# A change to a kernel

A Trainium2 kernel in raw Bass. Each change is traced through the code before it is run; then its result is given, and at the end why.

## The inputs

From the reference program:

~~~python
kernel_name = 'mk_sandwich_d2_jaxref_r8_b6bcf8'
~~~

The reference program's inputs, by name, type and shape:

~~~text
L0_attn_x: float32 [32, 256, 128]
L0_attn_W_q: float32 [64, 128]
L0_attn_W_k: float32 [64, 128]
L0_attn_W_v: float32 [1024, 128]
L0_attn_W_nudge: float32 [16, 4, 4]
L0_attn_chamber_bonus: float32 [16, 16]
L0_attn_W_out: float32 [128, 1024]
L0_attn_simple_roots: float32 [4, 4]
L0_ffn_w1_w: float32 [512, 128]
L0_ffn_w1_s: float32 [512]
L0_ffn_w2_w: float32 [512, 128]
L0_ffn_w2_s: float32 [512]
L0_ffn_h1_w: float32 [512, 512]
L0_ffn_h1_s: float32 [512]
L0_ffn_h2_w: float32 [512, 512]
L0_ffn_h2_s: float32 [512]
L0_ffn_w3_w: float32 [128, 512]
L0_ffn_w3_s: float32 [128]
L1_attn_Wi: float32 [128, 128]
L1_attn_bi: float32 [128]
L1_attn_Wh: float32 [128, 128]
L1_attn_bh: float32 [128]
L1_ffn_gate_w: float32 [128, 32]
L1_ffn_shared_gate_w: float32 [128, 256]
L1_ffn_shared_up_w: float32 [128, 256]
L1_ffn_shared_down_w: float32 [256, 128]
L1_ffn_routed_gate_w: float32 [32, 128, 256]
L1_ffn_routed_up_w: float32 [32, 128, 256]
L1_ffn_routed_down_w: float32 [32, 256, 128]
~~~

## The kernel

This version passes the check below. Parts that the changes do not touch are left out, as marked.

~~~python
from contextlib import ExitStack
import concourse.bass as bass
from concourse import mybir
F32 = mybir.dt.float32
F32R = mybir.dt.float32r
BF16 = mybir.dt.bfloat16
I32 = mybir.dt.int32
ALU = mybir.AluOpType
ACT = mybir.ActivationFunctionType
AX = mybir.AxisListType
P = 128
B, T, D = 32, 256, 128
HEADS, DH, DV = 16, 4, 64
# ... lines 14 to 18 left out
EPS = 1e-5
# ... lines 20 to 24 left out
HID = 512
HC = HID // P
CHUNK = 512
CT = CHUNK // P
E = 32
# ... lines 30 to 32 left out
SLOTS = NT + E
PAIRS = SLOTS // 2
OFF = P.bit_length() - 1
XS, SHARED, THIRD, ROW_ID, OWNER = 0, D, 2 * D, 3 * D, 3 * D + 1
ROW = 3 * D + 2
FILL = 4
SLOT_RING = 6
def wait(eng, sem, value):
    if isinstance(value, int) and value <= 0:
        return
    eng.wait_ge(sem, value)
def wait_apart(eng, sem, value, done):
    if not isinstance(value, int):
        value = eng.snap(eng.to_reg(value))
        eng.wait_ge(done, 1)
    wait(eng, sem, value)
def clear(nc, sems):
    with nc.Block() as block:
        @block.gpsimd
        def _(pool):
            for sem in sems:
                pool.sem_clear(sem)
def mixing_weights(nc, ctx, early):
    def sb(name, shape, dt=F32):
        return ctx.enter_context(nc.sbuf_tensor(name, shape, dt))
    mix = {"ident": sb("ident2", [P, P]), "before": sb("before", [P, P], BF16), "ones": sb("ones", [P, P], BF16),
           "pow_half": sb("pow_half2", [P, CT]), "rev": sb("rev", [P, E]),
# ... lines 60 to 66 stand in the diff
        mix[name] = [early.enter_context(nc.sbuf_tensor(f"{name}_{n}", [P, HC, HID], F32R)) for n in ("high", "low")]
    return mix
def attention_layer(nc, x, w_qk, w_v, w_rot, w_out, bonus0, bonus_step, x1_d, mix, mix_d, room, row_buf, sorted_d):
    with ExitStack() as ctx:
        def sb(name, shape, dt=F32):
            return ctx.enter_context(nc.sbuf_tensor(name, shape, dt))
        def ps(name, shape, dt=F32):
            return ctx.enter_context(nc.psum_tensor(name, shape, dt))
        def sem(name):
            return ctx.enter_context(nc.semaphore(name))
        SPAN = TT * HEADS * DV
        ident = sb("ident", [P, P])
        ident_b = sb("ident_b", [P, P], BF16)
        wqk = sb("wqk", [P, 2 * HEADS * DH])
        wv = sb("wv", [P, HEADS * DV])
        wrot = sb("wrot", [P, P])
        wout = sb("wout", [P, HEADS * DV // P, D])
        bon0 = sb("bon0", [P, HEADS, 8])
        bond = sb("bond", [P, HEADS, 8])
        pick = sb("pick", [P, GROUPS, AUG])
        high_row = sb("high_row", [P, HEADS])
# ... lines 88 to 90 left out
        pow_half = sb("pow_half", [P, 2, TT])
# ... lines 92 to 141 left out
        xnT_part = [[sb(f"xnT{k}_{i}", [P, T], F32R) for i in ("high", "low")] for k in range(2)]
# ... lines 143 to 184 left out
        def _(sp):
# ... lines 186 to 191 left out
            def mixing():
                for dst, src in ((whole["w1"], mix_d["w1"]), (whole["w2"], mix_d["w2"]),
                                 (whole["h1"], mix_d["h1"].rearrange("(c p) n -> p c n", p=P)),
                                 (whole["h2"], mix_d["h2"].rearrange("(c p) n -> p c n", p=P)),
                                 (mix["w3"][:], mix_d["w3"].rearrange("(c p) n -> p c n", p=P)),
                                 (mix["wi"][:], mix_d["wi"]), (mix["wh"][:], mix_d["wh"]),
                                 (mix["gate"][:], mix_d["gate"]), (mix["sc"][:], mix_d["scales"]),
                                 (mix["rb"][:], mix_d["rnn_bias"]),
                                 (mix["w3s"][:], mix_d["w3_s"].to_broadcast([P, D]))):
# ... lines 201 to 229 left out
        def _(pool):
            def const(ins):
                const.n += 1
                ins.then_inc(s["const"], 1)
                pool.wait_ge(s["const"], const.n)
# ... lines 235 to 238 left out
            const(pool.memset(pow_half[:], -0.5))
            const(pool.tensor_copy(ident_b[:], ident[:]))
            def late_constants():
# ... lines 242 to 258 left out
                pool.memset(row_buf[:, :, ROW_ID:ROW_ID + 1], 1.0).then_inc(s["blank"], 1)
                pool.wait_ge(s["w"], 96)
                const(pool.tensor_tensor(bond[:], bond[:], bon0[:], ALU.subtract))
# ... lines 262 to 268 left out
            def split(value, part, name, n):
# ... lines 270 to 272 left out
                for k in range(3):
                    pool.tensor_scalar(parts[k], v, 1.0, 0.0, ALU.mult, ALU.add).then_inc(s[name], 1)
                    c += 1
                    if k < 2:
                        wait_apart(pool, s[name], STEPS_K * n + c, s["const"])
                        pool.tensor_tensor(rest[k + (2 if name == "qsplit" else 0)][:], v, parts[k],
                                           ALU.subtract).then_inc(s[name], 1)
# ... lines 280 to 282 left out
            def rstd(y, m):
# ... lines 284 to 289 left out
                pool.tensor_scalar(ve_ya[:, h], mv_ya[:, h, :, 1], 1.0, EPS, ALU.mult, ALU.add).then_inc(s["ve"], 1)
                wait_apart(pool, s["ve"], n + 1, s["const"])
                pool.tensor_tensor(rstd_ya[:, h], ve_ya[:, h], pow_half[:, h], ALU.pow).then_inc(s["rstd"], 1)
            def bonus(n, between):
# ... lines 294 to 307 left out
                for r in range(1, 4):
# ... lines 309 to 312 left out
                    did(pool.tensor_tensor(t, pair[:, :, :, 1], pair[:, :, :, 0], ALU.subtract))
# ... lines 314 to 319 left out
            def split_weight(name, k):
                high, low = (part[:, k] for part in mix[name])
# ... lines 322 to 324 left out
                pool.tensor_tensor(low, whole[name][:, k], high.bitcast(F32), ALU.subtract)\
                    .then_inc(s["mix_split_g"], 1)
            def mixing_constants():
                pool.tensor_copy(mix["ident"][:], ident[:])
                pool.memset(mix["ones"][:], 1.0).then_inc(s["mix_const"], 1)
                pool.wait_ge(s["mix_const"], 1)
                pool.affine_select(out=mix["before"][:], in_=mix["ones"][:], compare_op=ALU.is_gt, fill=0.0, base=0,
                                   pattern=[[1, P]], channel_multiplier=-1)
                pool.memset(mix["pow_half"][:], -0.5)
                pool.iota(mix["rev"][:], pattern=[[-1, E]], base=E, channel_multiplier=0,
                          allow_small_or_imprecise_dtypes=True)
                pool.memset(mix["state"][:], 0.0)
                pool.tensor_tensor(mix["bias"][:], mix["rb"][:, 0:1], mix["rb"][:, 1:2], ALU.add)
                pool.tensor_scalar(mix["sc_half"][:], mix["sc"][:, 0, :], 0.5, 0.0, ALU.mult, ALU.add)\
                    .then_inc(s["mix_const"], 1)
                pool.wait_ge(s["mix_const"], 2)
                pool.tensor_tensor(mix["sc_prod"][:], mix["sc_half"][:], mix["sc"][:, 1, :], ALU.mult)
# ... lines 342 to 390 left out
        def _(pe):
# ... lines 392 to 471 left out
            def turn_operands(aug, name, f):
                wait(pe, s[name + "aug"], f + 1)
                for g in range(GROUPS):
                    for i in range(TT):
                        o = (g * TT + i) * P
                        mm = pe.transpose(turned_b[:, o:o + P],
                                          aug[:, i * HEADS + GH * g:i * HEADS + GH * (g + 1), :]
                                          .rearrange("p h c -> p (h c)"), ident_b[:])
                mm.then_inc(s[f"p_{name}aT"], 1)
            def step(b, f, n, m, z, y, par):
                scores(b, par, 0)
                if n is not None:
                    wait(pe, s["xn"], n + 1)
                    wait(pe, s["qraw"], n)
                    for i in range(TT):
                        mm = pe.transpose(front[:, i * P:(i + 1) * P], xn[:, i, :], ident[:])
                    mm.then_inc(s["p_xnT"], 1)
# ... lines 489 to 495 left out
                if n is not None:
# ... lines 497 to 499 left out
                    for i in range(TT):
                        mm = pe.matmul(front[:, T + i * P:T + (i + 1) * P], xnT[par][:, i * P:(i + 1) * P], wqk[:],
                                       start=True, stop=True)
                    mm.then_inc(s["p_qk"], 1)
# ... lines 504 to 509 left out
                if f is not None:
                    wait(pe, s["bon"], BON * (f + 1))
                    wait(pe, s["qaT"], f)
                    for i in range(TT):
                        mm = pe.matmul(turned[0:HEADS, i * P:(i + 1) * P], k5[:, i, :, DH], ident[:],
                                       start=True, stop=True)
                    mm.then_inc(s["p_bonT"], 1)
# ... lines 517 to 522 left out
                if n is not None:
                    wait(pe, s["qkn"], n + 1)
                    for i in range(TT):
                        mm = pe.transpose(front[:, i * P:(i + 1) * P], qkn[:, i].rearrange("p h c -> p (h c)"),
                                          ident[:])
                    mm.then_inc(s["p_qkT"], 1)
                if f is not None:
                    wait(pe, s["cmax"], f + 1)
                    for i in range(TT):
                        mm = pe.matmul(turned[:, T + i * HEADS:T + (i + 1) * HEADS], cmax[:, i * P:(i + 1) * P],
                                       ident[0:HEADS, 0:HEADS], start=True, stop=True)
                    mm.then_inc(s["p_cmax"], 1)
# ... lines 535 to 538 left out
                if n is not None:
                    wait(pe, s["qkT"], n + 1)
                    for i in range(TT):
                        mm = pe.matmul(front[:, T + i * P:T + (i + 1) * P], qkT[:, i * P:(i + 1) * P], wrot[:],
                                       start=True, stop=True)
                    mm.then_inc(s["p_rot"], 1)
# ... lines 545 to 554 left out
        def _(act):
# ... lines 556 to 629 left out
        def _(dve):
            def stats(src, stat, half, name, n):
                for i in range(TT):
                    m = dve.bn_stats(stat[:, i, :], src[:, i * D:(i + 1) * D])
                m.then_inc(s["stat_" + name], 1)
                wait_apart(dve, s["stat_" + name], n + 1, s["const"])
                for i in range(TT):
                    dve.bn_aggr(mv_ya[:, half, i, :], stat[:, i, :]).then_inc(s["mv_" + name], 1)
            def rsqrt(ssg, r, nt, nu, name, n, half):
# ... lines 639 to 643 left out
                did(dve.tensor_scalar(r[0][:].bitcast(I32), ssg[:].bitcast(I32), -0.5, float(MAGIC),
                                      ALU.mult, ALU.add))
                for k in range(3):
                    w = half if k == 2 else 0.5
# ... lines 648 to 652 left out
            def constants():
# ... lines 654 to 656 left out
                dve.tensor_tensor(wv_part[1][:], wv[:], wv_part[0][:].bitcast(F32),
                                  ALU.subtract).then_inc(s["wv_split"], 1)
                dve.wait_ge(s["const"], N_CONST)
                dve.tensor_tensor(back_row[:], high_row[:], low_row[:], ALU.subtract).then_inc(s["back_row"], 1)
# ... lines 661 to 685 left out
            pieces = [(whole[n], mix[n][0][:], mix[n][1][:]) for n in ("w1", "w2")] + \
                     [(whole["h1"][:, k], mix["h1"][0][:, k], mix["h1"][1][:, k]) for k in range(HC)]
            def split_weight(n):
# ... lines 689 to 692 left out
                dve.tensor_tensor(low, w, high.bitcast(F32), ALU.subtract).then_inc(s["mix_split_v"], 1)
            def step(b, f, n, m, z, y, par):
# ... lines 695 to 748 left out
                if n is not None:
                    wait(dve, s["xnT_high"], n + 1)
                    wait(dve, s["p_v"], 4 * (n - 1))
                    dve.tensor_tensor(xnT_part[par][1][:], xnT[par][:], xnT_part[par][0][:].bitcast(F32),
                                      ALU.subtract).then_inc(s["xnT_low"], 1)
# ... lines 754 to 772 left out
                if y is not None:
                    wait(dve, s["rstd"], y + 6)
                    for i in range(TT):
                        mm = dve.tensor_scalar(yn[:, i, :], y_sb[:, i * D:(i + 1) * D], mv_ya[:, 0, i, 0:1],
                                               rstd_ya[:, 0, i:i + 1], ALU.subtract, ALU.mult)
                    mm.then_inc(s["yn"], 1)
# ... lines 779 to 781 left out
                    dve.tensor_tensor(x1[:], yn[:], xr[:], ALU.add).then_inc(s["x1"], 1)
                if m is not None:
                    wait(dve, s["rstd"], m + 1)
                    wait(dve, s["p_xnT"], m)
                    for i in range(TT):
                        mm = dve.tensor_scalar(xn[:, i, :], xa[:, i, :], mv_ya[:, 1, i, 0:1],
                                               rstd_ya[:, 1, i:i + 1], ALU.subtract, ALU.mult)
                    mm.then_inc(s["xn"], 1)
            rounds(dve, step)
NC = B * T // CHUNK
STEPS = CHUNK // B
def part(t, i, n):
    return t[:, i * n:(i + 1) * n] if isinstance(i, int) else t[:, bass.ds(i * n, n)]
def mixing_experts(nc, early, x1_d, mix, wgu, row_buf, sorted_d, gate_up, down, sh_gate_up, sh_down, out):
    with ExitStack() as ctx:
        def sb(name, shape, dt=F32):
            return early.enter_context(nc.sbuf_tensor(name, shape, dt))
        def ps(name, shape, dt=F32):
            return ctx.enter_context(nc.psum_tensor(name, shape, dt))
        def sem(name):
            return ctx.enter_context(nc.semaphore(name))
# ... lines 803 to 809 stand in the diff
        x1c = sb("x1c", [P, CT, D])
        xn2 = sb("xn2", [P, CT, D])
        xn2T_part = [sb(f"xn2T_{n}", [P, CHUNK], F32R) for n in ("high", "low")]
        th = [sb(f"th{i}", [P, CHUNK]) for i in range(2)]
        hidden = wgu[:, E // 2:E // 2 + 3 * HC, :].rearrange("p (i c) n -> p i c n", i=3)
        hT = [hidden[:, i] for i in range(3)]
        x1v = sb("x1v", [P, CT, D])
        hs = sb("hs", [P, CT, D])
        y = sb("y", [P, CT, D])
        x2 = [sb(f"x2{i}", [P, CT, D]) for i in range(2)]
        xn3 = sb("xn3", [P, CT, D])
        xn3T = sb("xn3T", [P, CHUNK])
        xn4 = sb("xn4", [P, CT, D])
        stat = {n: sb("bstat_" + n, [P, CT, 6]) for n in "fyxhe"}
        mv = {n: sb("bmv_" + n, [P, CT, 2]) for n in "fyxhe"}
        ve = {n: sb("bve_" + n, [P, CT]) for n in "fyxhe"}
        rs = {n: sb("brs_" + n, [P, CT]) for n in "fyxhe"}
        top = sb("top", [P, CT])
        is_top = sb("is_top", [P, CT, E])
        rtop = sb("rtop", [P, CT, E])
        first = sb("first", [P, CT])
        tanh_top = sb("tanh_top", [P, CT])
        gate_val = sb("gate_val", [P, CT])
        pre = sb("pre", [P, CT, E])
        over = sb("over", [P, CT, E])
        full_i = sb("full_i", [P, E], I32)
        tiles_i = sb("tiles_i", [P, E], I32)
        added, total, behind, fresh, by, moved = (sb(n, [P, E]) for n in ("added", "total_p", "behind", "fresh", "by",
                                                                          "moved"))
        ones_e = sb("ones_e", [P, E])
        pages = [{n: sb(f"{n}{i}", [P, 1 if n == "next" else E]) for n in ("counts", "pages", "shift", "next", "base",
                                                                          "room")} for i in range(2)]
        pos = sb("pos", [P, CT])
        pos_i = [sb(f"pos_i{i}", [P, CT], I32) for i in range(2)]
# ... lines 844 to 846 left out
        sd = sb("sd", [P, IC, D])
        shid = sb("shid", [P, IC, CHUNK])
        xn4T = sb("xn4T", [P, CHUNK])
        onehot = sb("onehot", [P, CT, E], BF16)
        main = [ps(f"main{i}", [P, CHUNK]) for i in range(4)]
        yp = ps("yp", [P, CHUNK])
        turn = ps("turn", [P, CHUNK])
        xi = ps("xi", [P, CHUNK])
        route = ps("route", [P, CHUNK])
        early.close()
        def late(name, shape, dt=F32):
            return ctx.enter_context(nc.sbuf_tensor(name, shape, dt))
        xg = [late(f"xg{i}", [P, 2, ROW]) for i in range(SLOT_RING)]
        xgT, act_g, hid_g, hid_gT = ([late(f"{n}{i}", [P, I]) for i in range(2)] for n in ("xgT", "act_g", "hid_g",
                                                                                        "hid_gT"))
        ysum = [late(f"ysum{i}", [P, 2, D]) for i in range(2)]
        spare = 4 * HC * HID - SLOT_RING * 2 * ROW - 10 * I
        late("spare", [P, spare])
        wd = late("wd", [P, E, IC, D])
        res = [late(f"res{i}", [P, 2, D]) for i in range(SLOT_RING)]
        idx = [late(f"idx{i}", [P, 2], I32) for i in range(SLOT_RING)]
        slot_stat = late("slot_stat", [P, 2, 6])
        slot_mv = [late(f"slot_mv{i}", [P, 2, 2]) for i in range(2)]
        slot_ve = late("slot_ve", [P, 2])
        slot_rs = [late(f"slot_rs{i}", [P, 2]) for i in range(2)]
        names = ("const", "xc0", "xc1", "p_xn2T", "xn2", "xn2T", "xn2T_low",
                 "h1_high", "h1_low", "h2_low", "p_a", "p_g", "tanh", "ag", "h1", "p_h1", "p_h2", "h2", "h3",
                 "p_y", "y", "yn", "x2", "xn3", "p_xn3T", "xn3T", "p_xi", "p_step", "step", "p_state",
                 "hs", "xv", "hn", "x3",
                 "xn4", "p_xn4T", "xn4T", "p_logit", "top", "is_top", "rtop", "first", "onehot",
                 "tanh_top", "gate_val", "xs", "p_rank", "page", "pos",
                 "wsh", "wgu", "wd", "p_sg", "p_su", "stanh", "sag", "shid", "p_sd", "sh_out", "rows", "placed0",
                 "placed1", "p_xgT", "xgT", "p_gu", "act_g", "hid_g", "p_hT", "hid_gT", "p_yg", "idx", "ysum",
                 "slot_stat", "slot_mv", "slot_ve", "slot_rs", "slot_yn", "res")
        s = {name: sem("b_" + name) for name in names}
        for n in "fyxhe":
            for k in ("stat", "mv", "ve", "rs"):
                s[k + n] = sem(f"b_{k}_{n}")
        for r in range(SLOT_RING):
            s[f"xg{r}"] = sem(f"b_xg{r}")
            s[f"out{r}"] = sem(f"b_out{r}")
        N_CONST = 15
        PAGE = 20
        ctx.callback(clear, nc, list(s.values()))
        block = ctx.enter_context(nc.Block())
        def rounds(eng, step):
            def row(k, par):
                return [v if not isinstance(v, int) or 0 <= v < NC else None for v in
                        (k, k - 1, k - 2, k - 3, k - 4, k - 5)] + [par]
            for k in range(8):
                step(*row(k, k % 2))
            with eng.Fori(0, (NC - 8) // 2) as i:
                for par in range(2):
                    step(*row(2 * i + (8 + par), par))
            for k in range(NC, NC + 5):
                step(*row(k, k % 2))
        x1_rows = x1_d.rearrange("(c k u) b d -> c (u b) k d", k=CT, u=P // B)
        sorted_t = sorted_d.rearrange("(j k p) d -> j p k d", k=2, p=P)
        out_rows = out.rearrange("b t d -> (b t) d")
        def ring(r, g, d):
            return (r + d) % SLOT_RING, g + (r + d) // SLOT_RING
        def inside(j):
            return not isinstance(j, int) or 0 <= j < PAIRS
        def slot_rounds(eng, step):
            for m in range(-1, SLOT_RING):
                step(m, m % SLOT_RING, m // SLOT_RING)
            turns = PAIRS // SLOT_RING - 2
# ... lines 914 to 920 stand in the diff
                t = 2 * m + i
                if isinstance(t, int):
                    yield t, i, 0 <= t < SLOTS, 1 <= t <= SLOTS, 2 <= t <= SLOTS + 1
                else:
                    yield t, i, True, True, True
        def chunk_of(ap, c):
            return ap[c] if isinstance(c, int) else ap[bass.ds(c, 1)].rearrange("o p k d -> p (o k) d")
        @block.sync
        def _(sp):
            def gate_up_weights(e):
                sp.dma_start(wgu[:, e:e + 8, :], gate_up[e:e + 8].rearrange("e d i -> d e i")).then_inc(s["wgu"], 16)
            def step(p, a, c, v, h, q, par):
                if p is not None:
                    wait(sp, s["xn2"], p)
                    sp.dma_start(x1c[:], chunk_of(x1_rows, p)).then_inc(s[f"xc{par}"], 16)
                if v is not None:
                    wait(sp, s["x2"], v)
                    sp.dma_start(x1v[:], chunk_of(x1_rows, v)).then_inc(s["xv"], 16)
                if isinstance(p, int) and p == 1:
                    sp.dma_start(sgu[:], sh_gate_up).then_inc(s["wsh"], 16)
                    sp.dma_start(sd[:], sh_down.rearrange("(c p) d -> p c d", p=P)).then_inc(s["wsh"], 16)
                if isinstance(p, int) and 4 <= p < 6:
                    gate_up_weights(8 * (p - 4))
                if isinstance(v, int) and v == NC - 1:
                    sp.wait_ge(s["p_y"], NC)
                    gate_up_weights(E // 2)
                    gate_up_weights(E // 2 + 8)
                    for e in range(0, E, 8):
# ... lines 949 to 951 left out
            def load(j, r):
                sp.dma_start(xg[r][:], chunk_of(sorted_t, j)).then_inc(s[f"xg{r}"], 16)
# ... lines 954 to 956 left out
                load(j, j)
            def slots(m, r, g):
                if not isinstance(m, int) or 0 <= m < PAIRS - 4:
                    wait(sp, s["res"], m - 1)
                    load(m + 4, (r + 4) % SLOT_RING)
            slot_rounds(sp, slots)
            for r in range(SLOT_RING):
                sp.wait_ge(s[f"out{r}"], 32 * PAIRS // SLOT_RING)
        @block.gpsimd
        def _(pool):
            def const(ins):
                const.n += 1
                ins.then_inc(s["const"], 1)
                pool.wait_ge(s["const"], const.n)
            const.n = 0
            const(pool.memset(first_mark[:], 0.0))
            for name in ("counts", "pages", "shift", "next", "base", "room"):
                const(pool.memset(pages[0][name][:], 0.0))
            const(pool.memset(ones_e[:], 1.0))
            const(pool.iota(rid[:], pattern=[[P // B, CT]], base=0, channel_multiplier=T,
                            allow_small_or_imprecise_dtypes=True))
# ... lines 978 to 984 stand in the diff
                    if m == 0:
                        wait_apart(pool, s["p_h2"], HC * c, s["const"])
                    pool.tensor_tensor(hT_part[1][1][:, m, :], hT[1][:, m, :],
                                       hT_part[1][0][:, m, :].bitcast(F32), ALU.subtract).then_inc(s["h2_low"], 1)
            def rstd(n, c):
                wait_apart(pool, s["mv" + n], CT * (c + 1), s["const"])
                pool.tensor_scalar(ve[n][:], mv[n][:, :, 1], 1.0, EPS, ALU.mult, ALU.add).then_inc(s["ve" + n], 1)
                wait_apart(pool, s["ve" + n], c + 1, s["const"])
                pool.tensor_tensor(rs[n][:], ve[n][:], pow_half[:], ALU.pow).then_inc(s["rs" + n], 1)
            def step(p, a, c, v, h, q, par):
                if v is not None:
                    rstd("y", v)
                low_part(c, 0)
                if v is not None:
                    rstd("x", v)
                low_part(c, 1)
                low_part(c, 2)
                low_part(c, 3)
                if h is not None:
                    rstd("h", h)
                    rstd("e", h)
                if p is not None:
                    rstd("f", p)
                if q is not None:
                    wait_apart(pool, s["pos"], q + 1, s["const"])
                    wait_apart(pool, s["rows"], q + 1, s["const"])
                    wait_apart(pool, s["sh_out"], q + 1, s["const"])
                    for k in range(CT):
                        pool.indirect_dma_start(out=sorted_d[:, :], out_offset=bass.IndirectOffsetOnAxis(
                            ap=pos_i[par][:, k:k + 1], axis=0), in_=row_buf[1 - par][:, k, :], in_offset=None)\
# ... lines 1015 to 1031 stand in the diff
                            ap=idx[k][:, n:n + 1], axis=0), in_=res[k][:, n, :], in_offset=None,
                            bounds_check=B * T - 1, oob_is_err=False).then_inc(s[f"out{k}"], 16)
            slot_rounds(pool, slots)
        @block.tensor
        def _(pe):
            def turn4(src, name):
                for k in range(CT):
                    m = pe.transpose(turn[:, k * P:(k + 1) * P], src[:, k], ident[:])
                m.then_inc(s[name], 1)
            def rnn_step(r, t):
                wait(pe, s["step"], STEPS * r + t)
                o = t * B
                prev = (t - 1) % STEPS * B
                pe.matmul(xi[:, o:o + B], wh_sb[:], state[:, prev:prev + B], start=False, stop=(t == STEPS - 1),
                          skip_group_check=True).then_inc(s["p_step"], 1)
            pe.wait_ge(s["const"], N_CONST)
            def step(p, a, c, v, h, q, par):
                slots = iter(range(STEPS))
                def rnn(n=1):
                    if v is not None:
                        for _ in range(n):
                            t = next(slots, None)
                            if t is not None:
                                rnn_step(v, t)
                def layer(w, src, first, m):
# ... lines 1057 to 1069 left out
                    for k in range(HC):
                        if m == 0:
                            wait(pe, s["h1_low" if first else "h2_low"], HC * c + k + 1)
                        mm = pe.matmul(main[m % 2][:, :], w[0][:, k, m * P:(m + 1) * P], src[1][:, k, :],
                                       start=False, stop=(k == HC - 1))
                    mm.then_inc(s["p_h1" if first else "p_h2"], 1)
# ... lines 1076 to 1092 left out
                if q is not None:
                    wait(pe, s["pos"], q)
                    wait(pe, s["xn4T"], q + 1)
                    for k in range(CT):
                        m_ = pe.matmul(route[:, k * E:(k + 1) * E], xn4T[:, k * P:(k + 1) * P], gate_sb[:],
# ... lines 1098 to 1128 left out
                if v is not None:
                    wait(pe, s["xn3T"], v + 1)
                    wait(pe, s["step"], STEPS * v)
                    pe.matmul(xi[:, :], wi_sb[:], xn3T[:], start=True, stop=False,
                              skip_group_check=True).then_inc(s["p_xi"], 1)
                if q is not None:
                    wait(pe, s["onehot"], q + 1)
                    for k in range(CT):
                        for j in range(k):
                            pe.matmul(route[:, 128 + k * E:128 + (k + 1) * E], ones[:], onehot[:, j, :],
                                      start=(j == 0), stop=False)
                        pe.matmul(route[:, 128 + k * E:128 + (k + 1) * E], before[:], onehot[:, k, :],
                                  start=(k == 0), stop=True)
                    for j in range(CT):
                        m_ = pe.matmul(route[:, 256:256 + E], ones[:], onehot[:, j, :], start=(j == 0),
# ... lines 1144 to 1162 left out
                def output(m):
# ... lines 1164 to 1166 left out
                    for k in range(CT):
                        mm = pe.matmul(yp[:, k * P:(k + 1) * P], hT[2][:, m, k * P:(k + 1) * P], w3_sb[:, m, :],
                                       start=(m == 0 and k == 0), stop=(m == HC - 1), skip_group_check=True)
                    if m == HC - 1:
                        mm.then_inc(s["p_y"], 1)
# ... lines 1172 to 1181 left out
            pe.wait_ge(s["wgu"], 16 * (E // 8))
            pe.wait_ge(s["wd"], 16 * (E // 8))
            owners = {}
            def owner_of(r, i):
                return pe.value_load(xg[r][:].bitcast(I32)[0:1, i, OWNER:OWNER + 1], min_val=0, max_val=E - 1)
            def slots(m, r, g):
                for t, i, now, one, two in tiles_of(m):
# ... lines 1189 to 1196 left out
                    if two:
                        e = last if r and now else owner_of((r - 1) % SLOT_RING, i)
                        wait(pe, s["hid_gT"], t - 1)
                        wait(pe, s["ysum"], m - 2)
                        bank = (xi, route)[(r - 1) % 2]
                        for k in range(IC):
                            mm = pe.matmul(bank[:, i * D:(i + 1) * D], hid_gT[i][:, k * P:(k + 1) * P],
                                           wd[:, bass.ds(e, 1), k, :].rearrange("p o d -> p (o d)"),
                                           start=(k == 0), stop=(k == IC - 1))
                        mm.then_inc(s["p_yg"], 1)
                    if one:
                        wait(pe, s["hid_g"], t)
                        wait(pe, s["hid_gT"], t - 1)
                        for k in range(IC):
                            mm = pe.transpose(yp[:, k * P:(k + 1) * P], hid_g[1 - i][:, k * P:(k + 1) * P], ident[:])
                        mm.then_inc(s["p_hT"], 1)
                    if inside(m + 1) and i == 0:
                        k_, g_ = ring(r, g, 1)
                        wait(pe, s[f"xg{k_}"], 16 * (g_ + 1))
                        wait(pe, s["xgT"], m + 1)
                        for k in range(2):
                            mm = pe.transpose(turn[:, k * P:(k + 1) * P], xg[k_][:, k, XS:XS + D], ident[:])
                        mm.then_inc(s["p_xgT"], 1)
            slot_rounds(pe, slots)
        @block.scalar
        def _(act):
            act.wait_ge(s["const"], N_CONST)
            def step(p, a, c, v, h, q, par):
                slots = iter(range(STEPS))
                def rnn(n=1):
                    if v is not None:
                        for _ in range(n):
                            t = next(slots, None)
                            if t is not None:
# ... lines 1231 to 1233 left out
                                act.activation(state[:, t * B:(t + 1) * B], xi[:, t * B:(t + 1) * B], ACT.Tanh,
                                               bias=bias[:]).then_inc(s["step"], 1)
# ... lines 1236 to 1271 left out
                if q is not None:
                    wait(act, s["p_sd"], q + 1)
                    act.activation(row_buf[1 - par][:, :, SHARED:SHARED + D],
# ... lines 1275 to 1280 left out
                    if a is not None:
                        wait(act, s["p_a"], HC * a + m + 1)
                        wait(act, s["h1"], HC * a + m - 1)
                        act.activation(th[m % 2][:], main[2][:, :], ACT.Tanh,
                                       scale=sc_half[:, m:m + 1]).then_inc(s["tanh"], 1)
                    if c is not None:
                        rnn(2)
                    if m > 0:
                        high_part(m - 1)
                    if c is not None:
                        rnn()
                        wait(act, s["p_h2"], HC * c + m + 1)
                        if m == 0:
                            wait(act, s["p_y"], c)
                        act.activation(hT[2][:, m, :], main[m % 2][:, :], ACT.Gelu,
                                       scale=sc[:, 3, m:m + 1]).then_inc(s["h3"], 1)
                        rnn()
                high_part(HC - 1)
                rnn(STEPS)
                if v is not None:
                    wait(act, s["p_state"], v + 1)
# ... lines 1302 to 1307 stand in the diff
                        wait(act, s["p_gu"], t + 1)
                        wait(act, s["hid_g"], t - 1)
                        act.activation(act_g[i][:], main[2 * (r % 2) + i][:, 0:I], ACT.Silu).then_inc(s["act_g"], 1)
                    if one:
# ... lines 1312 to 1317 stand in the diff
            dve.wait_ge(s["const"], N_CONST)
            def stats(n, tiles, c):
                for k in range(CT):
                    m = dve.bn_stats(stat[n][:, k, :], tiles(k))
                m.then_inc(s["stat" + n], 1)
                wait_apart(dve, s["stat" + n], c + 1, s["const"])
                for k in range(CT):
                    dve.bn_aggr(mv[n][:, k, :], stat[n][:, k, :]).then_inc(s["mv" + n], 1)
            def apply(n, out, tiles, done, c):
                wait(dve, s["rs" + n], c + 1)
                for k in range(CT):
                    m = dve.tensor_scalar(out[:, k, :], tiles(k), mv[n][:, k, 0:1], rs[n][:, k:k + 1],
                                          ALU.subtract, ALU.mult)
                m.then_inc(s[done], 1)
                dve.wait_ge(s[done], c + 1)
            def step(p, a, c, v, h, q, par):
                cur, old = x2[1 - par], x2[par]
                third = row_buf[par][:, :, THIRD:THIRD + D]
                rows = row_buf[1 - par]
                rows_i = rows[:].bitcast(I32)
                def shared(m):
# ... lines 1339 to 1361 left out
                if a is not None:
                    wait(dve, s["xn2T"], a + 1)
                    wait(dve, s["p_g"], HC * a)
                    dve.tensor_tensor(xn2T_part[1][:], turn[:, :], xn2T_part[0][:].bitcast(F32),
                                      ALU.subtract).then_inc(s["xn2T_low"], 1)
# ... lines 1367 to 1370 left out
                if q is not None:
                    lg = route[:, 0:CT * E].rearrange("p (k e) -> p k e", e=E)
                    def wide(col):
                        return col[:].rearrange("p (k o) -> p k o", o=1).to_broadcast([P, CT, E])
# ... lines 1375 to 1380 left out
                    dve.tensor_tensor(rtop[:], is_top[:], rev[:].rearrange("p (o e) -> p o e", o=1)
                                      .to_broadcast([P, CT, E]), ALU.mult).then_inc(s["rtop"], 1)
# ... lines 1383 to 1388 left out
                def gated():
                    if q is not None:
# ... lines 1391 to 1396 left out
                        dve.tensor_scalar(rows_i[:, :, OWNER:OWNER + 1].rearrange("p k o -> p (k o)"), first[:], -1.0,
                                          float(E), ALU.mult, ALU.add)
                        dve.tensor_copy(rows_i[:, :, ROW_ID:ROW_ID + 1].rearrange("p k o -> p (k o)"), rid[:])\
# ... lines 1400 to 1402 left out
                def place():
# ... lines 1404 to 1411 left out
                    def all4(v):
                        return v[:].rearrange("p (o e) -> p o e", o=1).to_broadcast([P, CT, E])
                    ahead = route[:, 128:128 + CT * E].rearrange("p (k e) -> p k e", e=E)
                    wait(dve, s["p_rank"], q + 1)
                    did(dve.tensor_tensor(new["counts"][:], was["counts"][:], route[:, 256:256 + E], ALU.add))
# ... lines 1417 to 1419 left out
                    did(dve.tensor_tensor(added[:], new["pages"][:], was["pages"][:], ALU.subtract))
                    did(dve.tensor_tensor_scan(out=total[:], data0=ones_e[:], data1=added[:], initial=0.0,
                                               op0=ALU.mult, op1=ALU.add))
                    did(dve.tensor_tensor(behind[:], total[:], added[:], ALU.subtract))
                    did(dve.scalar_tensor_tensor(out=fresh[:], in0=behind[:], scalar=was["next"][:, 0:1],
                                                 in1=was["pages"][:], op0=ALU.add, op1=ALU.subtract))
                    did(dve.tensor_tensor(by[:], fresh[:], was["shift"][:], ALU.subtract))
# ... lines 1427 to 1429 left out
                    did(dve.tensor_tensor(new["next"][:], was["next"][:], total[:, E - 1:E], ALU.add))
                    did(dve.scalar_tensor_tensor(out=new["base"][:], in0=new["shift"][:], scalar=float(P),
                                                 in1=new["counts"][:], op0=ALU.mult, op1=ALU.add))
                    did(dve.scalar_tensor_tensor(out=new["room"][:], in0=new["pages"][:], scalar=float(P),
                                                 in1=new["counts"][:], op0=ALU.mult, op1=ALU.subtract))
# ... lines 1435 to 1442 left out
                def low_part(m):
                    wait(dve, s["h1_high"], HC * a + m + 1)
                    wait(dve, s["p_h1"], HC * a)
                    dve.tensor_tensor(hT_part[0][1][:, m, :], hT[0][:, m, :], hT_part[0][0][:, m, :].bitcast(F32),
                                      ALU.subtract).then_inc(s["h1_low"], 1)
# ... lines 1448 to 1467 left out
                        wait(dve, s[f"xc{par}"], 8 * (p - par) + 16)
                        stats("f", lambda k: x1c[:, k, :], p)
                for m, after in enumerate((recurrence_out, third_sum, router_norm, first_norm)):
                    if a is not None:
                        wait(dve, s["tanh"], HC * a + m + 1)
                        dve.scalar_tensor_tensor(out=th[m % 2][:], in0=th[m % 2][:], scalar=1.0,
                                                 in1=main[2][:, :], op0=ALU.add,
                                                 op1=ALU.mult).then_inc(s["ag"], 1)
                        wait(dve, s["p_g"], HC * a + m + 1)
                        wait(dve, s["h1_high"], HC * a)
                        dve.wait_ge(s["ag"], HC * a + m + 1)
                        dve.scalar_tensor_tensor(out=hT[0][:, m, :], in0=main[3][:, :],
                                                 scalar=sc_prod[:, m:m + 1], in1=th[m % 2][:], op0=ALU.mult,
                                                 op1=ALU.mult).then_inc(s["h1"], 1)
                    after()
                    if a is not None and m > 0:
                        low_part(m - 1)
                if a is not None:
                    low_part(HC - 1)
                if p is not None:
                    wait(dve, s["p_xn2T"], p)
# ... lines 1489 to 1529 stand in the diff
        return nc.dram_tensor(name, shape, F32).ap()
    x1_d = dram("x1_d", (T, B, D))
    sorted_d = dram("sorted_d", ((B - 6) * FILL * P, ROW))
    with ExitStack() as ctx:
        def sb(name, shape, dt=F32):
            return ctx.enter_context(nc.sbuf_tensor(name, shape, dt))
        wgu = sb("wgu", [P, E, 2 * I])
        row_buf = [sb(f"row_buf{i}", [P, CT, ROW]) for i in range(2)]
        with ExitStack() as early:
            mix = mixing_weights(nc, ctx, early)
            attention_layer(nc, t["x"], t["w_qk"], t["w_v"], t["w_rot"], t["w_out"], t["bonus0"], t["bonus1"], x1_d,
                            mix, t, wgu[:].rearrange("p e i -> p (e i)"), row_buf[0], sorted_d)
            mixing_experts(nc, early, x1_d, mix, wgu, row_buf, sorted_d, t["gate_up"], t["down"], t["sh_gate_up"],
                           t["sh_down"], out)
def host_layout(np, i):
    w_rot = np.zeros((P, P), np.float32)
    for h in range(HEADS):
        q = slice(DH * h, DH * (h + 1))
        k = slice(DH * (HEADS + h), DH * (HEADS + h + 1))
        w_rot[q, q] = i["L0_attn_W_nudge"][h]
        w_rot[k, k] = i["L0_attn_simple_roots"].T
    bonus = i["L0_attn_chamber_bonus"].reshape(1, HEADS, 8, 2)
    return {
# ... lines 1553 to 1566 left out
        "wi": i["L1_attn_Wi"].T,
        "wh": i["L1_attn_Wh"].T,
        "rnn_bias": np.stack([i["L1_attn_bi"], i["L1_attn_bh"]], 1),
        "gate": i["L1_ffn_gate_w"],
# ... lines 1571 to 1589 left out
~~~

## The check

Each version is built for the chip and then run in the instruction-level simulator with its race detector on. The run must end, and the outputs must be finite and agree with the reference within bounds. A version can fail by a data race, a semaphore race, a deadlock, NaN or inf, wrong values, a read of memory that it has not written, or a refusal by the build. The simulator fills memory that was never written with NaN and refuses most reads of bytes that still belong to an earlier tile. The race detector takes semaphore waits and drains, with what follows from them, as order. Queue order serves between TensorE's matmuls and transposes, except in the row-tile case below; on another engine it does not order a compute instruction's write after an earlier compute instruction's read, whatever the distance. It also counts as data races, when nothing orders them, two engines on one PSUM bank and 32-partition quadrant, reads included; two matmuls from different row tiles of one tiling mode into one bank and quadrant; and two Pool instructions in which different Q7 cores both read or both write the same 16 partitions, the cores being counted from each operand's start partition. A wait on an engine's compute instruction covers its earlier compute instructions. Most reads of SBUF or PSUM bytes last written under another tensor's name are refused, padding included.

## Change 1, to the kernel above

~~~diff
--- before.py
+++ after.py
@@ -60,7 +60,7 @@
            "state": sb("state", [P, CHUNK]), "w3": sb("w3_sb", [P, HC, D]), "sc": sb("sc", [P, 4, HC]),
            "sc_half": sb("sc_half", [P, HC]), "sc_prod": sb("sc_prod", [P, HC]), "w3s": sb("w3s", [P, D]),
            "wi": sb("wi_sb", [P, P]), "wh": sb("wh_sb", [P, P]), "rb": sb("rb", [P, 2]), "bias": sb("bias", [P, 1]),
-           "gate": sb("gate_sb", [P, E])}
+           "gate": sb("gate_sb", [P, E]), "eps": sb("eps", [P, 1])}
     for name in ("w1", "w2"):
         mix[name] = [sb(f"{name}_{n}", [P, HID], F32R) for n in ("high", "low")]
     for name in ("h1", "h2"):
@@ -803,7 +803,7 @@
         ident, before, ones, pow_half, rev, state = (mix[n] for n in ("ident", "before", "ones", "pow_half", "rev",
                                                                       "state"))
         w3_sb, sc, sc_half, sc_prod, w3s = (mix[n] for n in ("w3", "sc", "sc_half", "sc_prod", "w3s"))
-        wi_sb, wh_sb, bias, gate_sb = (mix[n] for n in ("wi", "wh", "bias", "gate"))
+        wi_sb, wh_sb, bias, gate_sb, eps = (mix[n] for n in ("wi", "wh", "bias", "gate", "eps"))
         w1_part, w2_part, h1_part, h2_part = (mix[n] for n in ("w1", "w2", "h1", "h2"))
         hT_part = [[sb(f"hT{i}_{n}", [P, HC, CHUNK], F32R) for n in ("high", "low")] for i in range(2)]
         first_mark = sb("first_mark", [P, 1])
@@ -914,7 +914,7 @@
             with eng.Fori(0, turns) as i:
                 for r in range(SLOT_RING):
                     step(SLOT_RING * i + (SLOT_RING + r), r, i + 1)
-            for m in range(SLOT_RING * (turns + 1), PAIRS + 3):
+            for m in range(SLOT_RING * (turns + 1), PAIRS + 4):
                 step(m, m % SLOT_RING, m // SLOT_RING)
         def tiles_of(m):
             for i in range(2):
@@ -978,7 +978,7 @@
             for u in range(P // B):
                 const(pool.memset(quad[u * B:(u + 1) * B, :], float(u * (1 - B * T))))
             const(pool.tensor_tensor(rid[:], rid[:], quad[:].to_broadcast([P, CT]), ALU.add))
-            const(pool.memset(slot_ve[:], 0.0))
+            const(pool.memset(eps[:], EPS))
             def low_part(c, m):
                 if c is not None:
                     wait_apart(pool, s["h2"], HC * c + m + 1, s["const"])
@@ -1015,17 +1015,14 @@
                             .then_inc(s[f"placed{1 - par}"], 16)
             rounds(pool, step)
             def slots(m, r, g):
-                j, i = m - 2, m - 3
+                j, i = m - 3, m - 4
                 if inside(j):
-                    wait_apart(pool, s["slot_mv"], 2 * (j + 1), s["const"])
-                    pool.tensor_scalar(slot_ve[:], slot_mv[r % 2][:, :, 1], 1.0, EPS, ALU.mult, ALU.add)\
-                        .then_inc(s["slot_ve"], 1)
                     wait_apart(pool, s["slot_ve"], j + 1, s["const"])
                     wait_apart(pool, s["slot_yn"], j - 1, s["const"])
-                    pool.tensor_tensor(slot_rs[r % 2][:], slot_ve[:], pow_half[:, 0:2], ALU.pow)\
+                    pool.tensor_tensor(slot_rs[(r + 1) % 2][:], slot_ve[:], pow_half[:, 0:2], ALU.pow)\
                         .then_inc(s["slot_rs"], 1)
                 if inside(i):
-                    k, _ = ring(r, g, -3)
+                    k, _ = ring(r, g, -4)
                     wait_apart(pool, s["res"], i + 1, s["const"])
                     for n in range(2):
                         pool.indirect_dma_start(out=out_rows[:, :], out_offset=bass.IndirectOffsetOnAxis(
@@ -1302,6 +1299,12 @@
                     wait(act, s["x3"], v)
                     act.activation(hs[:].rearrange("p k d -> p (k d)"), turn[:, :], ACT.Copy).then_inc(s["hs"], 1)
             rounds(act, step)
+            def variance(j, half):
+                if inside(j):
+                    wait(act, s["slot_mv"], 2 * (j + 1))
+                    wait(act, s["slot_rs"], j)
+                    act.activation(slot_ve[:], slot_mv[half][:, :, 1], ACT.Identity, bias=eps[:])\
+                       .then_inc(s["slot_ve"], 1)
             def slots(m, r, g):
                 for t, i, now, one, two in tiles_of(m):
                     if now:
@@ -1312,6 +1315,8 @@
                         wait(act, s["p_hT"], t)
                         wait(act, s["p_yg"], t - 2)
                         act.activation(hid_gT[1 - i][:], yp[:, 0:I], ACT.Copy).then_inc(s["hid_gT"], 1)
+                    if i == 0:
+                        variance(m - 3, (r + 1) % 2)
             slot_rounds(act, slots)
         @block.vector
         def _(dve):
@@ -1489,41 +1494,44 @@
                     apply("f", xn2, lambda k: x1c[:, k, :], "xn2", p)
             rounds(dve, step)
             def slots(m, r, g):
-                j = m - 2
-                k_, g_ = ring(r, g, -2)
+                j, n = m - 2, m - 4
                 for t, i, now, one, two in tiles_of(m):
                     if now:
                         wait(dve, s["act_g"], t + 1)
                         wait(dve, s["p_hT"], t - 1)
                         dve.tensor_tensor(hid_g[i][:], main[2 * (r % 2) + i][:, I:2 * I], act_g[i][:], ALU.mult)\
                            .then_inc(s["hid_g"], 1)
-                    if i == 0 and inside(j):
-                        wait(dve, s["p_yg"], 2 * (j + 1))
-                        wait(dve, s[f"out{k_}"], 32 * g_)
-                        dve.tensor_copy(idx[k_][:], xg[k_][:].bitcast(I32)[:, :, ROW_ID:ROW_ID + 1]
-                                        .rearrange("p k o -> p (k o)")).then_inc(s["idx"], 1)
-                        wait(dve, s["slot_rs"], j - 1)
-                        dve.tensor_tensor(ysum[r % 2][:], (xi, route)[r % 2][:, 0:2 * D].rearrange("p (k d) -> p k d", d=D),
-                                          xg[k_][:, :, SHARED:SHARED + D], ALU.add).then_inc(s["ysum"], 1)
-                        dve.wait_ge(s["ysum"], j + 1)
-                        for k in range(2):
-                            mm = dve.bn_stats(slot_stat[:, k, :], ysum[r % 2][:, k, :])
-                        mm.then_inc(s["slot_stat"], 1)
-                        wait_apart(dve, s["slot_stat"], j + 1, s["const"])
-                        for k in range(2):
-                            dve.bn_aggr(slot_mv[r % 2][:, k, :], slot_stat[:, k, :]).then_inc(s["slot_mv"], 1)
                     if i == 0 and inside(m + 1):
                         wait(dve, s["p_xgT"], m + 2)
                         wait(dve, s["p_gu"], 2 * m)
                         dve.tensor_copy(xgT[(r + 1) % 2][:], turn[:, 0:2 * P]).then_inc(s["xgT"], 1)
+                    if i == 0 and inside(n):
+                        k_, g_ = ring(r, g, -4)
+                        wait(dve, s["slot_rs"], n + 1)
+                        wait(dve, s[f"out{k_}"], 32 * g_)
+                        for k in range(2):
+                            mm = dve.tensor_scalar(res[k_][:, k, :], ysum[r % 2][:, k, :], slot_mv[r % 2][:, k, 0:1],
+                                                   slot_rs[r % 2][:, k:k + 1], ALU.subtract, ALU.mult)
+                        mm.then_inc(s["slot_yn"], 1)
+                        dve.wait_ge(s["slot_yn"], n + 1)
+                        dve.tensor_tensor(res[k_][:], res[k_][:], xg[k_][:, :, THIRD:THIRD + D], ALU.add)\
+                           .then_inc(s["res"], 1)
                 if inside(j):
-                    wait(dve, s["slot_rs"], j + 1)
+                    k_, g_ = ring(r, g, -2)
+                    wait(dve, s["p_yg"], 2 * (j + 1))
+                    wait(dve, s[f"out{k_}"], 32 * g_)
+                    dve.tensor_copy(idx[k_][:], xg[k_][:].bitcast(I32)[:, :, ROW_ID:ROW_ID + 1]
+                                    .rearrange("p k o -> p (k o)")).then_inc(s["idx"], 1)
+                    wait(dve, s["slot_ve"], j - 1)
+                    dve.tensor_tensor(ysum[r % 2][:], (xi, route)[r % 2][:, 0:2 * D].rearrange("p (k d) -> p k d", d=D),
+                                      xg[k_][:, :, SHARED:SHARED + D], ALU.add).then_inc(s["ysum"], 1)
+                    dve.wait_ge(s["ysum"], j + 1)
                     for k in range(2):
-                        mm = dve.tensor_scalar(res[k_][:, k, :], ysum[r % 2][:, k, :], slot_mv[r % 2][:, k, 0:1],
-                                               slot_rs[r % 2][:, k:k + 1], ALU.subtract, ALU.mult)
-                    mm.then_inc(s["slot_yn"], 1)
-                    dve.wait_ge(s["slot_yn"], j + 1)
-                    dve.tensor_tensor(res[k_][:], res[k_][:], xg[k_][:, :, THIRD:THIRD + D], ALU.add).then_inc(s["res"], 1)
+                        mm = dve.bn_stats(slot_stat[:, k, :], ysum[r % 2][:, k, :])
+                    mm.then_inc(s["slot_stat"], 1)
+                    wait_apart(dve, s["slot_stat"], j + 1, s["const"])
+                    for k in range(2):
+                        dve.bn_aggr(slot_mv[r % 2][:, k, :], slot_stat[:, k, :]).then_inc(s["slot_mv"], 1)
             slot_rounds(dve, slots)
 def build(nc, t, out):
     def dram(name, shape):
~~~

### Trace

1. The diff, hunk by hunk.
 - `mix` gains `eps` [P, 1], and `mixing_experts` unpacks it.
 - The last `slot_rounds` range ends at `PAIRS + 4`.
 - The `slot_ve` memset becomes an `eps` memset.
 - Pool: `j = m - 3`, `i = m - 4`. The variance `tensor_scalar` is gone, `slot_rs` is indexed `(r + 1) % 2`, and `k` comes from `ring(r, g, -4)`.
 - ACT: new `variance(m - 3, (r + 1) % 2)`, reading `slot_mv` and `eps`, writing `slot_ve`.
 - DVE: the final apply moves to `n = m - 4` inside i == 0. The idx/ysum/stats block moves to the end of the step with `j = m - 2`, and `slot_rs >= j - 1` becomes `slot_ve >= j - 1`.

2. Constants. Does `N_CONST = 15` still match? The counts are first_mark 1, six pages 7, ones_e 8, iota 9, four quad memsets 13, tensor_tensor 14, eps 15. ACT begins with `act.wait_ge(s["const"], N_CONST)`, so `eps` is written under its own name before its first read.

3. Operands. The new activation takes `slot_mv[half][:, :, 1]`, [P, 2] in SBUF, writes `slot_ve` [P, 2], and has a [P, 1] fp32 bias. The Trainium skill's ScalarE page gives `func(scale * in + bias)` with [128, 1] pointer operands and names identity among the cheap functions present in every set. The value is var + 1e-5, as before. The operands are legal.

4. Memory of `slot_ve`. The late tensors reuse bytes of the early ones. Could the ACT write meet an old reader? ACT first writes after `slot_mv >= 2`. That needs DVE's pair 0 stats, hence `p_yg >= 2`, which PE reaches only after its rounds. DVE's own early writes precede through the ysum wait. Pool no longer writes `slot_ve`; the ACT write precedes the pow read through `slot_ve >= j + 1`. `eps` lives in the outer context, before h1 and h2, so it shifts the early and late stacks together. The growth is tiny.

5. Index parity. SLOT_RING is 6, so r % 2 equals m % 2.
 - Pair 0: DVE stats at m = 2 use half 0. ACT at m = 3 has r = 3, half 0. Pool at m = 3 writes `slot_rs[0]`. DVE applies at m = 4 with r % 2 = 0.
 - Pair 5: stats at m = 7 (r = 1) use half 1. ACT and Pool at m = 8 (r = 2) use half 1. The apply at m = 9 (r = 3) uses half 1, and `ring(3, 1, -4)` gives k = 5, g = 0.
 - For m = 6, `ring(0, 1, -4)` gives k = 2, g = 0, which is pair 2.

6. Last trips. The left-out lines hide NT, so the ends stay symbolic. The last pair is L = PAIRS - 1. DVE takes its stats at PAIRS + 1, ACT and Pool handle it at PAIRS + 2, and DVE applies and Pool scatters at PAIRS + 3, which `range(..., PAIRS + 4)` includes. Other engines are stopped there by the bounds in `tiles_of` and `inside`; SP stops loading at PAIRS - 4. `tiles_of` still yields i = 0 when all flags are false, so `variance(L, ...)` is reached. In the dynamic turns m starts at 6 and ends at `SLOT_RING * (turns + 1) - 1`, at most PAIRS - 7, so the unconditional branches are in range.

7. Single `slot_ve`. Can ACT overwrite it while Pool reads? ACT waits `slot_rs >= j`, so the pow of pair j - 1 has finished. Pool waits `slot_ve >= j + 1`, which ACT cannot pass before Pool reads. No race.

8. `slot_mv` reuse. At m = 6 DVE writes half 0 for pair 4; the previous owner is pair 2. ACT's read is covered by `slot_ve >= 3`. DVE's own apply of pair 2 read it earlier in this step, and queue order would not suffice. `dve.wait_ge(s["slot_yn"], 3)` stands between. At m = 2 and 3 there is no previous owner.

9. `ysum` reuse. The same `slot_yn` wait covers the apply's read. The bn_stats reads of pair j - 2 were covered by its `slot_stat` wait.

10. `slot_stat`. The removed `slot_rs >= j + 1` used to prove that `bn_aggr` was done in the same step. Is bn_stats of pair j + 1 now a write after an unordered read? It follows `dve.wait_ge(s["ysum"], j + 2)` on a DVE instruction issued after that bn_aggr. A wait on an engine's compute instruction covers its earlier compute instructions. Closed.

11. `slot_rs`. Pool writes parity j after `slot_yn >= j - 1`, which covers pair j - 2's apply. DVE reads after `slot_rs >= n + 1`, which also implies ACT's `slot_ve` and DVE's `slot_mv` completion.

12. `res`, `idx`, `xg`. Pair n = 6g + k waits `out >= 32 * g`, both scatters of pair n - 6, before writing `res`. The same count guards idx for pair j. Pool scatters after `res >= i + 1`; idx was written two DVE steps earlier and is covered. SP loads pair m + 4 into pair m - 2's slot after `res >= m - 1`. The last DVE read of that slot is the THIRD add carrying that increment. Pair m - 2's owner reads and down matmuls precede its `p_yg`, which precedes `res`.

13. PSUM. DVE reads `(xi, route)[r % 2]` for pair m - 2. PE at step m writes the other bank; at m + 1 it returns after `ysum >= m - 1`, which includes pair m - 2. Moving the read later does not escape that wait.

14. Cycles. PE step m waits `ysum` of pair m - 3, the tail of DVE step m - 1. That tail needs `act_g` of tile 2m - 1, from PE and ACT step m - 1, and `p_yg` of pair m - 3, from PE step m - 2. ACT step m waits for that same tail, which asks `slot_ve` only of pair m - 5. DVE step m waits for the pow of pair m - 4, made by Pool step m - 1 from ACT step m - 1 and DVE step m - 2. Pool step m - 1 next waits for `res` of pair m - 5, made in DVE step m - 1. Every edge goes backward.

15. Loading under the longer latency. PE at step 5 needs xg of pair 6, loaded by SP at m = 2 after `res >= 1`. That comes from DVE step 4, whose `p_xgT >= 6` asks for pair 5, transposed at PE step 4. Pair 5 needs no more than `res >= 0`, that is, no wait. In steady state pair m + 4 is needed at PE step m + 3 and freed at DVE step m + 2. The ring of six still suffices with nothing to spare.

16. Forecast. No place leads to a failure. The riskiest new access is the tail `bn_aggr` into `slot_mv[r % 2]`, with readers on ACT and DVE; `wait(dve, s["slot_ve"], j - 1)` and `dve.wait_ge(s["slot_yn"], n + 1)` close it. The remaining doubt lies in left-out lines and registers for the extra dynamic waits. A pass is expected.

Verdict before the run: it passes the check (chance of passing: 88 in 100).

### Result

The version passed the check. It also gave the right result on a Trainium2 chip.

## Why change 1 passed

A near version read memory that it had not written, or went out of bounds:

~~~text
RuntimeError: Attempt to read data for sbuf tensor eps (id: 229) accessed memory that's potentially conflicting with
  - xn2T_low (line 798, 
~~~

From that version to this one:

~~~diff
--- before.py
+++ after.py
@@ -61,5 +61,5 @@
            "sc_half": sb("sc_half", [P, HC]), "sc_prod": sb("sc_prod", [P, HC]), "w3s": sb("w3s", [P, D]),
            "wi": sb("wi_sb", [P, P]), "wh": sb("wh_sb", [P, P]), "rb": sb("rb", [P, 2]), "bias": sb("bias", [P, 1]),
-           "gate": sb("gate_sb", [P, E])}
+           "gate": sb("gate_sb", [P, E]), "eps": sb("eps", [P, 1])}
     for name in ("w1", "w2"):
         mix[name] = [sb(f"{name}_{n}", [P, HID], F32R) for n in ("high", "low")]
@@ -804,5 +804,5 @@
                                                                       "state"))
         w3_sb, sc, sc_half, sc_prod, w3s = (mix[n] for n in ("w3", "sc", "sc_half", "sc_prod", "w3s"))
-        wi_sb, wh_sb, bias, gate_sb = (mix[n] for n in ("wi", "wh", "bias", "gate"))
+        wi_sb, wh_sb, bias, gate_sb, eps = (mix[n] for n in ("wi", "wh", "bias", "gate", "eps"))
         w1_part, w2_part, h1_part, h2_part = (mix[n] for n in ("w1", "w2", "h1", "h2"))
         hT_part = [[sb(f"hT{i}_{n}", [P, HC, CHUNK], F32R) for n in ("high", "low")] for i in range(2)]
@@ -869,5 +869,4 @@
         slot_mv = [late(f"slot_mv{i}", [P, 2, 2]) for i in range(2)]
         slot_ve = late("slot_ve", [P, 2])
-        eps = late("eps", [P, 1])
         slot_rs = [late(f"slot_rs{i}", [P, 2]) for i in range(2)]
         names = ("const", "xc0", "xc1", "p_xn2T", "xn2", "xn2T", "xn2T_low",
~~~

The easiest place to break is the lifetime of `eps`. `const(pool.memset(eps[:], EPS))` runs once, before the rounds. Its only reader, `act.activation(slot_ve[:], ..., bias=eps[:])`, runs in the slot phase, after them.

Tensors made by `sb` in `mixing_experts` come from `early.enter_context`. After `early.close()`, those made by `late` may take the same bytes. DVE writes `xn2T_part[1]`, the tensor `xn2T_low`, during the rounds.

The near version had `eps = late("eps", [P, 1])`. Its message refuses the read of `eps` because the bytes conflict with `xn2T_low`. The likely course is memset, then overwriting in the rounds, then the read. No semaphore wait helps, since the constant itself is gone.

This version puts `"eps": sb("eps", [P, 1])` into `mixing_weights`, whose `sb` enters the outer `ctx`. The bytes therefore stay reserved through both phases. The rule comes from the check's text and the message, the lifetimes from the code.

The old `const(pool.memset(slot_ve[:], 0.0))` also wrote a `late` tensor early. It did no harm because Pool's `tensor_scalar` rewrote `slot_ve` before each read.

The reordered slot pipeline holds through `slot_ve >= j - 1`, `slot_yn >= n + 1` and `ysum >= m - 2`.

The trace in hindsight. The forecast was right. Step 4 decided the closest risk with "`eps` lives in the outer context, before h1 and h2", but used it for the stack shift and did not say that the rounds would destroy a late `eps`. Step 2 alone proves only an early write, which the near version also had. Steps 8, 10 and 13 recount correctly: pair 4 waits for `slot_ve` 3, `ysum >= j + 2` covers pair j's `bn_aggr`, and PE at m + 1 waits for `ysum >= m - 1`. Step 16 named `bn_aggr` as riskiest, while the near run points to `eps`. The pass settles the doubts about left-out lines and registers for this build. Step 6 kept the loop ends symbolic because NT is left out.

To carry over. When a change adds a constant set once before a phase and read after it, check which allocation context holds it: bytes shared with the phase's own tensors will be overwritten, whatever the semaphores say.
